# A change to a kernel

A Trainium2 kernel in raw Bass. Each change is traced through the code before it is run; then its result is given, and at the end why.

## The inputs

The reference program's inputs, by name, type and shape:

~~~text
x: float32 [1, 2048, 256]
ctx_1024: float32 [1, 1601, 256]
mask_BxSxS2_ik1: int32 [1, 2048, 1601]
L0_attn_wq: float32 [256, 256]
L0_attn_w_down: float32 [256, 128]
L0_attn_wk_up: float32 [128, 256]
L0_attn_wv_up: float32 [128, 256]
L0_attn_wo: float32 [256, 256]
L0_xattn_Wq: float32 [1024, 256]
L0_xattn_bq: float32 [1024]
L0_xattn_Wk: float32 [1024, 256]
L0_xattn_bk: float32 [1024]
L0_xattn_Wv: float32 [1024, 256]
L0_xattn_bv: float32 [1024]
L0_xattn_Wo: float32 [256, 1024]
L0_xattn_bo: float32 [256]
L0_ffn_weight: float32 [256, 256]
L0_ffn_ln_gamma: float32 [256]
L0_ffn_ln_beta: float32 [256]
~~~

## The kernel

This version passes the check below. Parts that the changes do not touch are left out, as marked.

~~~python
from contextlib import ExitStack
import concourse.bass as bass
from concourse import mybir
F32 = mybir.dt.float32
BF16 = mybir.dt.bfloat16
F32R = mybir.dt.float32r
I32 = mybir.dt.int32
U32 = mybir.dt.uint32
ALU = mybir.AluOpType
ACT = mybir.ActivationFunctionType
AX_X = mybir.AxisListType.X
ReduceOp = bass.bass_isa.ReduceOp
P = 128
T, E = 2048, 256
EC = E // P
H, D = 16, 16
HALF = D // 2
TILES = T // P
BLK = 512
NB = T // BLK
TPB = BLK // P
PAGE = 64
G = 4
NG = H // G
# ... lines 25 to 33 stand in the diff
STACK = SHIFTED + TPB
S2 = 1601
S2_TILES = -(-S2 // P)
S2_TAIL = S2 - (S2_TILES - 1) * P
DH = 1024
HC = DH // P
X_SCALE = float(DH) ** -0.5
X_FILL = -(2.0 ** 15) / X_SCALE
QB, FFN_EPS, FFN_LN_EPS = 128.0, 1e-5, 1e-3
# ... lines 43 to 68 stand in the diff
    return views
# ... lines 70 to 81 stand in the diff
        return ctx.enter_context(nc.sbuf_tensor(name, shape, dt))
# ... lines 83 to 105 stand in the diff
    w_lat = room[:, 512:512 + EC * P].rearrange("p (c e) -> p c e", c=EC)
    w_k, w_v, lat_t = room[:, 768:1024], room[:, 1024:1280], room[:, 1280:1280 + BLK]
    xn = attn
    stats = sb("stats", [P, TILES, 6])
# ... lines 110 to 114 left out
    warm = sb("warm", [P, P + BLK], F32R)
# ... lines 116 to 135 left out
    lat_ready = sem("lat_ready")
    lat_copied = sem("lat_copied")
    v_ready = sem("v_ready")
    v_copied = sem("v_copied")
# ... lines 140 to 155 stand in the diff
    s_ready = sem("s_ready")
    exp_done = sem("exp_done")
    pv_done = sem("pv_done")
    o_copied = sem("o_copied")
# ... lines 160 to 162 left out
    units = [max_units(b) for b in range(NB)]
    steps = [TPB * (b + 1) for b in range(NB)]
    order = [(b, g) for b in range(NB) for g in range(NG)]
    stream = []
    for k, (b, _) in enumerate(order):
# ... lines 168 to 171 left out
    def cut(k):
        if k + 2 >= len(order):
            return len(stream)
        b, g = order[k + 2]
        return stream.index(("unit", k + 2, 0)) + AHEAD[b][min(g, 1)] + 1
# ... lines 177 to 192 left out
        for at, (what, kk, n) in enumerate(parts[k + 1]):
# ... lines 194 to 196 left out
    def index(b, g):
        return g + NG * b
    def first_col(b, s):
        return max(0, s - TPB * b) * P
    def following(b, g):
        if g + 1 < NG:
            return b, g + 1
        return (b + 1, 0) if b + 1 < NB else None
    def groups(b, body):
        for g in range(NG):
            body(b, g)
    with nc.Block() as block:
        @block.sync
        def _(sp):
            x_tiles = io["x"].rearrange("(t p) e -> p t e", p=P)
            for tb in range(NB):
                tiles = slice(tb * TPB, (tb + 1) * TPB)
# ... lines 214 to 256 stand in the diff
                    src = io[source].rearrange("(c p) e -> p c e", p=P)[:, first:last, :]
                    sp.dma_start(into[name][:, :, 0:E], src).then_inc(prefetched, 16)
                sp.dma_start(into["ctx_t"], io["ctxT"].rearrange("(c p) s -> p c s", p=P)).then_inc(prefetched, 16)
                with nc.allow_non_contiguous_dma(reason="bias vectors by partition"):
                    for name, source in (("cw_q", "bq"), ("b_k", "bk"), ("b_v", "bv")):
                        src = io[source].rearrange("(c p o) -> p c o", p=P, o=1)
# ... lines 263 to 271 stand in the diff
            nc.gpsimd.memset(minus_half[:, :], -0.5).then_inc(const_ready, 1)
            nc.gpsimd.memset(eps[:, :], LN_EPS).then_inc(const_ready, 1)
            nc.gpsimd.memset(v_all[:, :, :, D:VW], 1.0).then_inc(const_ready, 1)
            pool.wait_ge(const_ready, 3)
            def norm(tb):
                tiles = slice(tb * TPB, (tb + 1) * TPB)
# ... lines 278 to 280 left out
                nc.gpsimd.tensor_tensor(rstd[:, tiles], var[:, tiles], minus_half[:, :], ALU.pow)\
                    .then_inc(rstd_done, 1)
            def rotate(tb):
                for u in range(4):
# ... lines 285 to 309 stand in the diff
                for k in range(TPB):
                    nc.vector.bn_stats(out=stats[:, tb * TPB + k, :], in_=x[:, tb * TPB + k, :])\
                        .then_inc(stats_done, 1)
# ... lines 313 to 315 left out
            def norm(tb):
                dve.wait_ge(rstd_done, tb + 1)
                for k in range(TPB):
                    t = tb * TPB + k
                    nc.vector.tensor_scalar(xn[:, t, :], x[:, t, :], mv[:, t, 0:1], rstd[:, t:t + 1],
                                            ALU.subtract, ALU.mult).then_inc(xn_ready, 1)
            def turn_by_angle(tb, s):
                dve.wait_ge(qk_ready, tb * 2 + s + 1)
                even, odd = qk_bank[s]
                for u, a, b in ((2 * s, cos, sin), (2 * s + 1, sin, cos)):
                    if tb:
                        dve.wait_ge(rot_done, (tb - 1) * 4 + u + 1)
                    nc.vector.tensor_tensor(prod_a[:, u, :], even, a[:, tb, :], ALU.mult).then_inc(prod_done, 1)
# ... lines 329 to 346 stand in the diff
            dve.wait_ge(x_loaded[1], 16)
            measure(1)
            norm(0)
            for tb in range(NB):
                if tb + 2 < NB:
                    dve.wait_ge(x_loaded[tb + 2], 16)
                    measure(tb + 2)
                if tb == 0:
# ... lines 355 to 367 stand in the diff
                    dve.wait_ge(m_ready, at + 1)
                    if what == "unit":
# ... lines 370 to 377 stand in the diff
                        if n == len(units[b]) - 1:
# ... lines 379 to 392 stand in the diff
                            dve.wait_ge(out_done, index(b, g))
                        view = bank.rearrange("p (r h w) -> p r h w", r=TPB, h=G)
                        nc.vector.reciprocal(rsum[:, :, :], view[:, :, :, D]).then_inc(rsum_done, 1)
                        dve.wait_ge(rsum_done, index(b, g) + 1)
                        dst = attn[:, TPB * b:TPB * (b + 1), g * G * D:(g + 1) * G * D]
                        nc.vector.tensor_tensor(dst.rearrange("p r (h d) -> p r h d", h=G), view[:, :, :, 0:D],
                                                rsum[:, :, :].unsqueeze(3).to_broadcast([P, TPB, G, D]),
                                                ALU.mult).then_inc(out_done, 1)
                        dve.wait_ge(out_done, index(b, g) + 1)
# ... lines 402 to 407 left out
        def _(act):
            nc.scalar.dma_start(w_q, io["wq"].rearrange("(c p) e -> p c e", p=P)).then_inc(w_loaded, 16)
            nc.scalar.dma_start(w_lat, io["w_down"].rearrange("(c p) e -> p c e", p=P)).then_inc(w_loaded, 16)
            nc.scalar.dma_start(w_k, io["wk_up"]).then_inc(w_loaded, 16)
            nc.scalar.dma_start(w_v, io["wv_up"]).then_inc(w_loaded, 16)
            for tb in range(NB):
                for name, tile in (("cos", cos), ("sin", sin)):
                    src = bass.AP(io[name].tensor, tb * BLK, [[T, HALF], [0, H], [1, BLK]])
                    nc.scalar.dma_start(tile[:, tb, :], src).then_inc(rope_loaded[tb], 16)
            def take(tb):
                for c in range(EC):
# ... lines 419 to 422 left out
                    nc.scalar.activation(xn_t[:, tb % 2, c, :], x_bank[c], ACT.Copy).then_inc(xt_copied, 1)
            def latent(tb):
                act.wait_ge(lat_ready, tb + 1)
                if tb:
                    act.wait_ge(qk_ready, tb * 2)
                    act.wait_ge(v_ready, tb * 2)
                nc.scalar.activation(lat_t, lat_bank, ACT.Copy).then_inc(lat_copied, 1)
            def values(tb, k):
                act.wait_ge(v_ready, tb * 2 + k + 1)
# ... lines 432 to 443 stand in the diff
                if tb + 1 < NB:
# ... lines 445 to 463 stand in the diff
                if n >= 2:
                    act.wait_ge(pv_done, n - 1)
                for h in range(G):
                    act.wait_ge(s_ready, n * G + h + 1)
# ... lines 468 to 487 stand in the diff
        @block.tensor
        def _(pe):
            def turn(tb):
# ... lines 491 to 498 left out
            def queries(tb):
                pe.wait_ge(xt_copied, tb * EC + EC)
                if tb:
                    pe.wait_ge(prod_done, tb * 8 - 4)
# ... lines 503 to 514 left out
            def keys(tb):
                pe.wait_ge(lat_copied, tb + 1)
                if tb:
                    pe.wait_ge(prod_done, tb * 8)
# ... lines 519 to 522 left out
            def values(tb):
                if tb:
                    pe.wait_ge(v_copied, tb * 2)
                for k in range(TPB):
                    last = nc.tensor.matmul(v_bank[k // 2][:, (k % 2) * E:(k % 2 + 1) * E],
                                            lat_t[:, k * P:(k + 1) * P], w_v, start=True, stop=True)
                    if k % 2:
                        last.then_inc(v_ready, 1)
            def maxima(entries):
                for what, b, g, n, at, since_last, bank in entries:
# ... lines 533 to 547 stand in the diff
                            last = nc.tensor.transpose(bank[:, r * P:(r + 1) * P], out_t[:, g, r * P:(r + 1) * P],
                                                       ident[:, :])
                        last.then_inc(m_ready, 1)
                        pe.wait_ge(m_ready, at + 1)
                        pe.sem_inc(o_turned, 1)
            def scores(b, g, s, h):
                n = s_base(b, g) + s
# ... lines 555 to 564 stand in the diff
                pe.wait_ge(exp_done, n * G + G)
                if s == 0:
                    pe.wait_ge(o_copied, index(b, g))
                for h in range(G):
                    last = nc.tensor.matmul(o_bank[32 * h:32 * h + VW, col:BLK], v_all[:, s, g * G + h, :],
                                            probs[:, s % 2, h, col:BLK], start=s == 0, stop=s == steps[b] - 1)
                last.then_inc(pv_done, 1)
            def group(b, g):
                entries = list(entries_of(b, g))
                pairs = [((b, g), s) for s in range(1, steps[b])]
                if following(b, g):
                    pairs.append((following(b, g), 0))
                weights = [BLK - first_col(where[0], s) for where, s in pairs]
                done = 0
                for i, (where, s) in enumerate(pairs):
                    if s == 0:
# ... lines 581 to 587 stand in the diff
                        maxima(entries[done:int(due)])
                        done = max(done, int(due))
                    weigh(b, g, s - 1 if s else steps[b] - 1)
# ... lines 591 to 593 left out
                if not following(b, g):
                    weigh(b, g, steps[b] - 1)
            pe.wait_ge(warm_ready, 1)
            for n in range(24):
                half = slice(n % 2 * 64, n % 2 * 64 + 54)
# ... lines 599 to 606 left out
            for tb in range(NB):
                if tb + 1 < NB:
                    turn(tb + 1)
                keys(tb)
                values(tb)
                if tb + 1 < NB:
                    latents(tb + 1)
                    queries(tb + 1)
# ... lines 615 to 625 stand in the diff
                if b + 1 < NB:
                    stack_in(b + 1)
                groups(b, group)
            maxima(entries_of(NB, 0))
def fold(nc, ctx, io, keep, psum):
    def sb(name, shape, dt=F32):
        return ctx.enter_context(nc.sbuf_tensor(name, shape, dt))
    def sem(name):
        return ctx.enter_context(nc.semaphore(name))
# ... lines 635 to 641 stand in the diff
    b_o = sb("b_o", [P, E])
    w_vo, ones = keep["w_vo"], keep["ones"]
    row_w = sb("row_w", [P, E + 1])
# ... lines 645 to 649 left out
    attn_t = sb("attn_t", [P, EC, BLK])
# ... lines 651 to 695 left out
    with nc.Block() as block:
        @block.sync
        def _(sp):
            sp.dma_start(b_o[:, :], bass.AP(io["bo"].tensor, 0, [[0, P], [1, E]])).then_inc(b_o_loaded, 16)
            sp.dma_start(ffn_w[:, :, :], io["ffn_w"].rearrange("(c p) e -> p c e", p=P)).then_inc(ffn_w_loaded, 16)
# ... lines 701 to 704 left out
            for h in range(2):
                sp.dma_start(keep["mask"][:, h, :], masks[h]).then_inc(keep["mask_loaded"][h], 16)
        @block.gpsimd
        def _(pool):
            nc.gpsimd.memset(eps[:, :], LN_EPS).then_inc(set_done, 1)
            nc.gpsimd.memset(minus_half[:, :], -0.5).then_inc(set_done, 1)
            nc.gpsimd.memset(ones[:, :], 1.0).then_inc(ones_set, 1)
# ... lines 712 to 725 left out
        def _(dve):
# ... lines 727 to 732 left out
            def norm(tb):
# ... lines 734 to 744 left out
                for k in range(TPB):
                    nc.vector.tensor_scalar(xn[:, k, :], x[:, tb * TPB + k, :], mv[:, k, 0:1], rstd[:, k:k + 1],
                                            ALU.subtract, ALU.mult).then_inc(xn_ready, 1)
# ... lines 748 to 779 left out
            nc.vector.tensor_tensor(w_tern[:, :, :], above[:, :, :], ffn_w[:, :, :], ALU.subtract).then_inc(tern_step, 1)
        @block.scalar
        def _(act):
            def take(n):
                act.wait_ge(w_ready, n + 1)
                bank = w_bank[n % 2]
                dst = {2: w_qk[:, 0, :], 3: w_qk[:, 1, :], 4: w_vo[:, 0, :], 5: w_vo[:, 1, :], 6: bias_c[:, :]}[n]
                last = nc.scalar.activation(dst, bank[:, 0:EC if n == 6 else E], ACT.Copy)
                last.then_inc(w_copied, 1)
            def turn_attn(tb):
                act.wait_ge(y_ready, tb * 2)
                for c in range(EC):
                    act.wait_ge(a_ready, tb * EC + c + 1)
                    nc.scalar.activation(attn_t[:, c, :], a_bank[c], ACT.Copy).then_inc(a_copied, 1)
            def turn_norm(tb):
                for c in range(EC):
                    act.wait_ge(n_ready, in_n.index(("norm", tb)) * EC + c + 1)
                    nc.scalar.activation(x2_t[:, c, tb, :], n_bank[c], ACT.Copy).then_inc(n_copied, 1)
            def query(tb):
                act.wait_ge(n_ready, in_n.index(("query", tb)) * EC + EC)
# ... lines 800 to 803 left out
            steps = {"turn": turn_attn, "norm": turn_norm, "query": query,
# ... lines 805 to 809 left out
        def _(pe):
# ... lines 811 to 814 left out
            def job(n):
# ... lines 816 to 819 left out
                bank, c = w_bank[n % 2], n % 2
# ... lines 821 to 854 left out
            def normed(tb):
                pe.wait_ge(xn_ready, tb * TPB + TPB)
                pe.wait_ge(n_copied, in_n.index(("norm", tb)) * EC)
# ... lines 858 to 862 left out
            def query(tb):
                pe.wait_ge(n_copied, in_n.index(("query", tb)) * EC)
# ... lines 865 to 870 left out
            def total(_):
# ... lines 872 to 874 left out
                nc.tensor.matmul(sum_at, ones[:, :], abs_sum[:, :], start=True, stop=True).then_inc(abs_everywhere, 1)
            steps = {"turn": turn, "output": output, "norm": normed, "query": query, "job": job, "sum": total}
            for what, n in ORDER:
                steps[what](n)
def cross(nc, ctx, io, keep, psum):
    def sb(name, shape, dt=F32):
        return ctx.enter_context(nc.sbuf_tensor(name, shape, dt))
    def sem(name):
        return ctx.enter_context(nc.semaphore(name))
    x, ident = keep["x"], keep["ident"]
    ctx_t, v_out = keep["ctx_t"], keep["v_out"]
# ... lines 886 to 888 left out
    zeros = sb("zeros_s2", [P, S2])
# ... lines 890 to 909 left out
    NCH = len(CHUNKS)
# ... lines 911 to 918 left out
    v_ready = sem("v_ready3")
# ... lines 920 to 954 left out
    with nc.Block() as block:
        @block.sync
        def _(sp):
            masks = io["mask"].rearrange("(t p) s -> t p s", p=P)
            with sp.Fori(0, PAIRS - 1) as k:
                for h in range(2):
                    sp.wait_ge(e_taken, 2 * k + h + 1)
                    sp.dma_start(mask[:, h, :], masks[2 * k + (h + 2)]).then_inc(mask_loaded[h], 16)
        @block.gpsimd
        def _(pool):
            nc.gpsimd.memset(zeros[:, :], 0.0).then_inc(set_done, 1)
# ... lines 966 to 984 left out
            def finish(i):
# ... lines 986 to 988 left out
                if isinstance(i, int):
                    row = x3[:, i, :]
                else:
                    row = x3[:, bass.ds(i, 1), :].rearrange("p o e -> p (o e)")
                nc.gpsimd.tensor_tensor(row, zg[:, :], beta[:, :], ALU.add).then_inc(xn3_done, 1)
# ... lines 994 to 1011 left out
        def _(dve):
# ... lines 1013 to 1023 left out
            def scale_row(i):
# ... lines 1025 to 1027 left out
                nc.vector.tensor_scalar(z[:, :], x[:, i, :], mv[:, 0:1], scale[:, :],
                                        ALU.subtract, ALU.mult).then_inc(z_done, 1)
# ... lines 1030 to 1033 left out
            def body(i, h, last):
                for n, (j, m) in enumerate(CHUNKS):
                    if n % 2:
                        rows = P if n < NCH - 1 else S2_TAIL
                        dve.wait_ge(y_ready, i)
                        dve.wait_ge(t_ready, i * NCH + n + 1)
                        nc.vector.tensor_copy(p_t[0:rows, j:j + m, :].rearrange("p j q -> p (j q)"),
                                              t_bank[n % 3][0:rows, 0:m * P]).then_inc(t_copied_v, 1)
# ... lines 1042 to 1066 left out
        def _(act):
            def prepare(i, h):
                act.wait_ge(e_ready, i - 1)
                src = queries[:, :, :, :].rearrange("p c b t -> p c (b t)")[:, :, bass.ds(i * P, P)]
                nc.scalar.activation(qc_t[:, h, :, :], src, ACT.Copy).then_inc(qc_copied, 1)
# ... lines 1072 to 1075 left out
            def body(i, h, last):
                if not isinstance(i, int) or i + 2 < TILES:
                    prepare(i + 2, h)
                for n, (j, m) in enumerate(CHUNKS):
                    if n % 2 == 0:
                        act.wait_ge(y_ready, i)
                        act.wait_ge(t_ready, i * NCH + n + 1)
                        nc.scalar.activation(p_t[:, j:j + m, :].rearrange("p j q -> p (j q)"),
                                             t_bank[n % 3][:, 0:m * P], ACT.Copy).then_inc(t_copied_a, 1)
# ... lines 1085 to 1087 left out
            for h in range(2):
                src = queries[:, :, 0, h * P:(h + 1) * P]
                nc.scalar.activation(qc_t[:, h, :, :], src, ACT.Copy).then_inc(qc_copied, 1)
            for n, tiles in enumerate(V_JOBS):
                act.wait_ge(v_ready, n + 1)
                for m, j in enumerate(tiles):
                    rows = keys_of(j)
# ... lines 1095 to 1099 left out
            for tb in range(NB):
                for c in range(EC):
                    act.wait_ge(x3_turned, tb * EC + c + 1)
                    nc.scalar.activation(x3_t[:, c, tb, :], x_bank[tb][c], ACT.Copy).then_inc(x3_copied, 1)
        @block.tensor
        def _(pe):
# ... lines 1106 to 1114 left out
            def body(i, h, last):
# ... lines 1116 to 1118 left out
                for n, (j0, m) in enumerate(CHUNKS):
                    if n == 3:
                        pe.wait_ge(t_copied_a, i * (NCH - NCH // 2) + 1)
                    for j in range(j0, j0 + m):
                        keys = P if j < S2_TILES - 1 else S2_TAIL
# ... lines 1124 to 1127 left out
                for n, (j0, m) in enumerate(CHUNKS):
# ... lines 1129 to 1132 left out
                    for j in range(j0, j0 + m):
                        keys = P if j < S2_TILES - 1 else S2_TAIL
# ... lines 1135 to 1138 left out
            for n, tiles in enumerate(V_JOBS):
# ... lines 1140 to 1146 left out
                last.then_inc(v_ready, 1)
# ... lines 1148 to 1162 left out
def feed(nc, ctx, io, keep, psum):
    def sb(name, shape, dt=F32):
        return ctx.enter_context(nc.sbuf_tensor(name, shape, dt))
    def sem(name):
        return ctx.enter_context(nc.semaphore(name))
# ... lines 1168 to 1170 left out
    ones, ident = keep["ones"], keep["ident"]
# ... lines 1172 to 1189 left out
    with nc.Block() as block:
        @block.sync
        def _(sp):
            out = io["out"].rearrange("(b t p) e -> b p t e", p=P, t=TPB)
            for tb in range(NB):
                sp.wait_ge(y_added, tb * TPB + TPB)
                sp.dma_start(out[tb], y[:, tb % 2, :, :]).then_inc(y_sent[tb % 2], 16)
            for n in range(2):
                sp.wait_ge(y_sent[n], 16 * NB // 2)
        @block.vector
        def _(dve):
# ... lines 1201 to 1230 left out
        def _(act):
# ... lines 1232 to 1238 left out
        def _(pe):
            pe.wait_ge(top_done, 1)
            nc.tensor.transpose(top_row, top[:, :], ident[:, :]).then_inc(top_turned, 1)
            pe.wait_ge(top_found, 1)
            nc.tensor.matmul(top_all, ones[0:1, :], top_1[:, :], start=True, stop=True).then_inc(top_everywhere, 1)
# ... lines 1244 to 1254 left out
def build(nc, io):
    with ExitStack() as outer:
        def sb(name, shape, dt=F32):
            return outer.enter_context(nc.sbuf_tensor(name, shape, dt))
        psum = outer.enter_context(nc.psum_tensor("psum", [P, 8 * BLK], F32))
        keep = {"x": sb("x_sb", [P, TILES, E]), "ident": sb("ident", [P, P])}
        with ExitStack() as own:
# ... lines 1262 to 1280 stand in the diff
            keep["mask"] = sbo("mask", [P, 2, S2], I32)
            keep["gamma_row"] = sbo("gamma_row", [P, E])
            keep["beta_row"] = sbo("beta_row", [P, E])
            keep["mask_loaded"] = [own.enter_context(nc.semaphore(f"mask_loaded{n}")) for n in range(2)]
            keep["rows_loaded"] = own.enter_context(nc.semaphore("rows_loaded"))
            keep["bias_c"] = sbo("bias_c", [P, EC])
            keep["v_out"] = sbo("v_out", [P, S2_TILES, E])
            keep["w_tern"] = sbo("w_tern", [P, EC, E])
            keep["beta"] = sbo("beta", [P, 1])
# ... lines 1290 to 1294 left out
            with ExitStack() as ctx:
                cross(nc, ctx, io, keep, psum)
            with ExitStack() as ctx:
                feed(nc, ctx, io, keep, psum)
def rope_tables():
    import numpy as np
    inv = 1.0 / 10000.0 ** (np.arange(0, D, 2, dtype=np.float32) / D)
    ang = np.outer(np.arange(T, dtype=np.float32), inv)
    return (np.ascontiguousarray(np.cos(ang).astype(np.float32).T),
            np.ascontiguousarray(np.sin(ang).astype(np.float32).T))
# ... lines 1305 to 1318 stand in the diff
           L0_xattn_Wq, L0_xattn_bq, L0_xattn_Wk, L0_xattn_bk, L0_xattn_Wv, L0_xattn_bv, L0_xattn_Wo, L0_xattn_bo,
           L0_ffn_weight, L0_ffn_ln_gamma, L0_ffn_ln_beta):
    import numpy as np
# ... lines 1322 to 1325 left out
    arrays = {
        "x": np.asarray(x)[0], "wq": even_then_odd(L0_attn_wq), "w_down": L0_attn_w_down,
        "wk_up": even_then_odd(L0_attn_wk_up),
        "wv_up": L0_attn_wv_up, "wo": L0_attn_wo, "cos": cos, "sin": sin,
        "ctxT": np.asarray(ctx_1024)[0].T, "mask": np.asarray(mask_BxSxS2_ik1)[0],
        "Wq": L0_xattn_Wq, "Wk": L0_xattn_Wk, "Wv": L0_xattn_Wv, "WoT": np.asarray(L0_xattn_Wo).T,
        "bq": L0_xattn_bq, "bk": L0_xattn_bk, "bv": L0_xattn_bv, "bo": L0_xattn_bo,
        "ident": np.eye(P, dtype=np.float32), "q_extra": q_extra, "k_extra": k_extra,
        "ffn_w": L0_ffn_weight, "gamma": L0_ffn_ln_gamma, "beta": L0_ffn_ln_beta,
    }
    arrays = {name: np.ascontiguousarray(a) for name, a in arrays.items()}
# ... lines 1337 to 1343 stand in the diff
    return got.results[0]["out"].reshape(1, T, E)
~~~

## The check

Each version is built for the chip and then run in the instruction-level simulator with its race detector on. The run must end, and the outputs must be finite and agree with the reference within bounds. A version can fail by a data race, a semaphore race, a deadlock, NaN or inf, wrong values, a read of memory that it has not written, or a refusal by the build. The simulator fills memory that was never written with NaN and refuses most reads of bytes that still belong to an earlier tile.

## Change 1, to the kernel above

~~~diff
--- before.py
+++ after.py
@@ -25,9 +25,13 @@
 VW = D + 1
 LN_EPS = 1e-5
 ATTN_SCALE = float(D) ** -0.5
-Q_PIECES = [0, 0, 0, 1, 1, 2]
-K_PIECES = [0, 1, 2, 0, 1, 0]
+Q_PIECES = [0, 0, 1]
+K_PIECES = [0, 1, 0]
+PIECES = 2
 COPIES = len(Q_PIECES)
+PAR = 2
+HP = H // PAR
+ROOM = P // PAR
 TERM_ROWS = D * COPIES
 SHIFT_ROWS = 2
 SHIFTED = TERM_ROWS + SHIFT_ROWS
@@ -43,26 +47,29 @@
 def banks(psum, first, n=1):
     return psum[:, first * BLK:(first + n) * BLK]
 def load_piece(dma, io, rows, s, b, n, loaded):
-    row = H * BLK
     piece = io["pieces"][s, b, n]
     for j in copies((Q_PIECES, K_PIECES)[s], n):
-        src = bass.AP(piece.tensor, piece.offset, [[row, D], [1, row]])
-        dst = rows[j:TERM_ROWS:COPIES, :, :].rearrange("p h t -> p (h t)")
-        dma.dma_start(dst, src).then_inc(loaded, 16)
+        for par in range(PAR):
+            src = bass.AP(piece.tensor, piece.offset + par * HP * BLK, [[H * BLK, D], [1, HP * BLK]]).bitcast(F32R)
+            at = par * ROOM
+            dst = rows[at + j:at + TERM_ROWS:COPIES, :, :].rearrange("p h t -> p (h t)")
+            dma.dma_start(dst, src).then_inc(loaded, 16)
 def copies(order_of, n):
     return [j for j, m in enumerate(order_of) if m == n]
 def load_extra_rows(dma, io, q_rows, k_rows, loaded):
     for name, rows in (("q_extra", q_rows), ("k_extra", k_rows)):
         table = io[name]
-        src = bass.AP(table.tensor, 0, [[BLK, STACK - TERM_ROWS], [0, H], [1, BLK]]).bitcast(BF16)
-        dma.dma_start(rows[TERM_ROWS:STACK, :, :], src).then_inc(loaded, 16)
+        src = bass.AP(table.tensor, 0, [[BLK, STACK - TERM_ROWS], [0, HP], [1, BLK]]).bitcast(F32R)
+        for par in range(PAR):
+            at = par * ROOM
+            dma.dma_start(rows[at + TERM_ROWS:at + STACK, :, :], src).then_inc(loaded, 16)
 def front_views(q_stacks):
     room = (("cw_q", HC, E + 1), ("wo", EC, E), ("b_k", HC, 1), ("b_v", HC, 1), ("cw_o", 5, E)), \
            (("cw_k", HC, E), ("cw_v", HC, E)), \
            (("ctx_t", EC, S2), ("cw_o_rest", HC - 5, E))
     views = {}
-    for stack, names in zip(q_stacks, room):
-        flat, at = stack[:, :, :].rearrange("p h t -> p (h t)").bitcast(F32), 0
+    for stack, names in zip(q_stacks[:NB - 1], room):
+        flat, at = stack[:, :, :].rearrange("p h t -> p (h t)"), 0
         for name, chunks, width in names:
             views[name] = flat[:, at:at + chunks * width].rearrange("p (c e) -> p c e", c=chunks)
             at += chunks * width
@@ -70,12 +77,14 @@
 TURN_LAG = 3
 AHEAD = [(10, 10), (14, 14), (18, 18), (24, 24)]
 def max_units(b):
-    units = [[(h, r, c, BLK, 0)] for c in range(b) for r in range(TPB) for h in range(G)]
+    heads = [(par, n) for n in range(G // PAR) for par in reversed(range(PAR))]
+    units = [[(par, n, r, c, BLK, 0)] for c in range(b) for r in range(TPB) for par, n in heads]
     for r in range(TPB):
         keys = P * (r + 1)
-        per = BLK // keys
-        per = per if G % per == 0 else 1
-        units += [[(h + n, r, b, keys, n * keys) for n in range(per)] for h in range(0, G, per)]
+        if G // PAR * keys <= BLK:
+            units += [[(par, n, r, b, keys, n * keys) for n in range(G // PAR)] for par in reversed(range(PAR))]
+        else:
+            units += [[(par, n, r, b, keys, 0)] for par, n in heads]
     return units
 def self_attention(nc, ctx, io, keep, psum):
     def sb(name, shape, dt=F32):
@@ -83,23 +92,22 @@
     def sem(name):
         return ctx.enter_context(nc.semaphore(name))
     x, ident, v_all, attn = keep["x"], keep["ident"], keep["v_all"], keep["attn"]
-    q_stack, k_stack = keep["q_stack"], keep["k_stack"]
+    q_stack, k_stack, q_room = keep["q_stack"], keep["k_stack"], keep["q_room"]
     probs = sb("probs", [P, 2, G, BLK])
     out_t = sb("out_t", [P, NG, BLK])
     part_max = sb("part_max", [P, G, TPB, NB])
     neg_max = sb("neg_max", [P, G * TPB])
-    shift = sb("shift", [G * TPB, SHIFT_ROWS, P], BF16)
+    neg_parts = sb("neg_parts", [P, PAR, SHIFT_ROWS, G // PAR * TPB], F32R)
+    shift = sb("shift", [PAR * SHIFT_ROWS * G // PAR * TPB, P], F32R)
     rsum = sb("rsum", [P, TPB, G])
     def whole(tile):
         return tile[:, :, :].rearrange("p h t -> p (h t)")
     half = 4 * BLK
-    rot, rest = (whole(q_stack[2]).bitcast(F32)[:, n * half:(n + 1) * half].rearrange("p (u t) -> p u t", u=4)
-                 for n in range(2))
-    prod_a, prod_b = (whole(q_stack[3]).bitcast(F32)[:, n * half:(n + 1) * half].rearrange("p (u t) -> p u t", u=4)
+    rot = whole(q_room[2])[:, 0:half].rearrange("p (u t) -> p u t", u=4)
+    xn_t = whole(q_room[2])[:, half:2 * half].rearrange("p (r c t) -> p r c t", r=2, c=EC)
+    prod_a, prod_b = (whole(q_room[3])[:, n * half:(n + 1) * half].rearrange("p (u t) -> p u t", u=4)
                       for n in range(2))
-    piece = [whole((k_stack[2], k_stack[2], k_stack[3])[n])[:, n % 2 * 2 * half:(n % 2 + 1) * 2 * half]
-             .rearrange("p (r u t) -> p r u t", r=2, u=4) for n in range(3)]
-    xn_t = whole(k_stack[3]).bitcast(F32)[:, half:2 * half].rearrange("p (r c t) -> p r c t", r=2, c=EC)
+    piece = [whole(k_stack[2 + n]).rearrange("p (r u t) -> p r u t", r=2, u=4) for n in range(PIECES)]
     cos, sin = (probs[:, n, :, :] for n in range(2))
     room = out_t[:, :, :].rearrange("p g t -> p (g t)")
     w_q = room[:, 0:EC * E].rearrange("p (c e) -> p c e", c=EC)
@@ -140,16 +148,15 @@
     qk_ready = sem("qk_ready")
     prod_done = sem("prod_done")
     rot_done = sem("rot_done")
-    rest_done = sem("rest_done")
-    piece_done = [sem(f"piece_done{n}") for n in range(3)]
-    piece_done_k = sem("piece_done_k")
-    piece_sent = [sem(f"piece_sent{n}") for n in range(3)]
+    piece_done = [sem(f"piece_done{n}") for n in range(PIECES)]
+    piece_sent = [sem(f"piece_sent{n}") for n in range(PIECES)]
     stack_loaded = [sem(f"stack_loaded{b}") for b in range(NB)]
     extra_loaded = [sem(f"extra_loaded{b}") for b in range(NB)]
     o_cleared = sem("o_cleared")
     m_ready = sem("m_ready")
     m_read = sem("m_read")
     neg_max_done = sem("neg_max_done")
+    neg_parts_done = sem("neg_parts_done")
     shift_done = sem("shift_done")
     shift_sent = sem("shift_sent")
     prefetched = sem("prefetched")
@@ -214,43 +221,16 @@
                 sp.dma_start(x[:, tiles, :], x_tiles[:, tiles, :]).then_inc(x_loaded[tb], 16)
                 if tb == 0:
                     sp.dma_start(ident[:, :], io["ident"]).then_inc(ident_loaded, 16)
-            for b in range(2):
-                load_extra_rows(sp, io, q_stack[b], k_stack[b], extra_loaded[b])
             def send(tb, n):
                 for s in range(2):
-                    if n == 2:
-                        sp.wait_ge((piece_done[2], piece_done_k)[s], tb * 2 + 2)
-                    else:
-                        sp.wait_ge(piece_done[n], tb * 4 + 2 * s + 2)
+                    sp.wait_ge(piece_done[n], tb * 4 + 2 * s + 2)
                     sp.dma_start(io["pieces"][s, tb, n].rearrange("u p t -> p u t"),
-                                 piece[n][:, tb % 2, 2 * s:2 * s + 2, :]).then_inc(piece_sent[n], 16)
-            def load(tb, n, which=(0, 1)):
-                sp.wait_ge(piece_sent[n], 32 * (tb + 1))
-                for s in which:
-                    load_piece(sp, io, (q_stack, k_stack)[s][tb], s, tb, n, stack_loaded[tb])
-            for tb in range(2):
-                send(tb, 0)
-                send(tb, 1)
-                load(tb, 0)
-                send(tb, 2)
-                load(tb, 1)
-                load(tb, 2)
-            for tb in range(2, NB):
-                for n in range(3):
+                                 piece[n][:, tb % 2, 2 * s:2 * s + 2, :].bitcast(F32)).then_inc(piece_sent[n], 16)
+            for tb in range(NB):
+                for n in range(PIECES):
                     send(tb, n)
-            sp.wait_ge(prod_done, 8 * NB)
-            sp.wait_ge(v_ready, 2 * NB)
-            for n in range(3):
-                sp.wait_ge(piece_sent[n], 32 * NB)
-            for b in range(2, NB):
-                load_extra_rows(sp, io, q_stack[b], k_stack[b], extra_loaded[b])
-            late = [(b, n, (s,)) for b in range(2, NB) for n, s in ((0, 0), (0, 1), (1, 0), (1, 1), (2, 0), (2, 1))]
-            for k in range(2 * NG):
-                sp.wait_ge(shift_sent, 16 * SHIFT_ROWS * (k + 1))
-                for b, n, which in late[len(late) * k // (2 * NG):len(late) * (k + 1) // (2 * NG)]:
-                    load(b, n, which)
             def prefetch():
-                into = front_views(keep["q_stack"])
+                into = front_views(keep["q_room"])
                 for name, source, first, last in (("wo", "wo", 0, EC), ("cw_q", "Wq", 0, HC), ("cw_k", "Wk", 0, HC),
                                                   ("cw_v", "Wv", 0, HC), ("cw_o", "WoT", 0, 5),
                                                   ("cw_o_rest", "WoT", 5, HC)):
@@ -263,9 +243,9 @@
                         dst = into[name][:, :, E:E + 1] if name == "cw_q" else into[name]
                         sp.dma_start(dst, src).then_inc(prefetched, 16)
             sp.wait_ge(pv_done, s_base(NB - 1, 0))
-            sp.wait_ge(shift_sent, 16 * SHIFT_ROWS * (NG * (NB - 1) + 2))
+            sp.wait_ge(shift_sent, 16 * PAR * (NG * (NB - 1) + 2))
             prefetch()
-            sp.wait_ge(shift_sent, 16 * SHIFT_ROWS * NG * NB)
+            sp.wait_ge(shift_sent, 16 * PAR * NG * NB)
             sp.wait_ge(prefetched, 16 * 10)
         @block.gpsimd
         def _(pool):
@@ -285,25 +265,47 @@
                     pool.wait_ge(prod_done, tb * 8 + 2 * u + 2)
                     if tb:
                         pool.wait_ge(piece_done[0], (tb - 1) * 4 + u + 1)
-                        pool.wait_ge(rest_done, (tb - 1) * 4 + u + 1)
+                        pool.wait_ge(piece_done[1], (tb - 1) * 4 + u + 1)
                     op = ALU.add if u % 2 else ALU.subtract
                     nc.gpsimd.tensor_tensor(rot[:, u, :], prod_a[:, u, :], prod_b[:, u, :], op).then_inc(rot_done, 1)
-            def last_piece(tb):
-                if tb >= 2:
-                    pool.wait_ge(piece_sent[2], 32 * (tb - 1))
-                for u in range(2):
-                    pool.wait_ge(rest_done, tb * 4 + u + 1)
-                    pool.wait_ge(piece_done[1], tb * 4 + u + 1)
-                    nc.gpsimd.tensor_tensor(piece[2][:, tb % 2, u, :], rest[:, u, :], piece[1][:, tb % 2, u, :],
-                                            ALU.subtract).then_inc(piece_done[2], 1)
+            def load(tb, n, which=(0, 1)):
+                pool.wait_ge(piece_sent[n], 32 * (tb + 1))
+                for s in which:
+                    load_piece(nc.gpsimd, io, (q_stack, k_stack)[s][tb], s, tb, n, stack_loaded[tb])
+            def send_shift(b, g):
+                pool.wait_ge(shift_done, index(b, g) + 1)
+                half, own = G // PAR, SHIFT_ROWS * G // PAR * TPB
+                for par in range(PAR):
+                    at = par * ROOM + TERM_ROWS
+                    dst = q_stack[b][at:at + SHIFT_ROWS, g * half:(g + 1) * half, :]
+                    src = shift[par * own:(par + 1) * own, :]
+                    nc.gpsimd.dma_start(dst, src).then_inc(shift_sent, 16)
             norm(0)
             norm(1)
             norm(2)
+            for b in range(2):
+                load_extra_rows(nc.gpsimd, io, q_stack[b], k_stack[b], extra_loaded[b])
             for tb in range(NB):
                 rotate(tb)
-                last_piece(tb)
                 if tb == 0:
                     norm(3)
+                if tb:
+                    for n in range(PIECES):
+                        if tb < NB - 1:
+                            load(tb - 1, n)
+            pool.wait_ge(prod_done, 8 * NB)
+            pool.wait_ge(v_ready, 2 * NB)
+            for n in range(PIECES):
+                pool.wait_ge(piece_sent[n], 32 * NB)
+            for b in range(2, NB):
+                load_extra_rows(nc.gpsimd, io, q_stack[b], k_stack[b], extra_loaded[b])
+            late = [(b, n, (s,)) for b in range(2, NB) for n in range(PIECES) for s in range(2)]
+            for k, (b, g) in enumerate(order):
+                send_shift(b, g)
+                if k < 2 * NG:
+                    pool.wait_ge(shift_sent, 16 * PAR * (k + 1))
+                    for into, n, which in late[len(late) * k // (2 * NG):len(late) * (k + 1) // (2 * NG)]:
+                        load(into, n, which)
         @block.vector
         def _(dve):
             def measure(tb):
@@ -329,18 +331,12 @@
                     nc.vector.tensor_tensor(prod_b[:, u, :], odd, b[:, tb, :], ALU.mult).then_inc(prod_done, 1)
             def remainder(tb):
                 for u in range(4):
-                    if tb and u < 2:
-                        dve.wait_ge(piece_done[2], (tb - 1) * 2 + u + 1)
+                    if tb >= 2 and u == 0:
+                        dve.wait_ge(piece_sent[1], 32 * (tb - 1))
                     dve.wait_ge(piece_done[0], tb * 4 + u + 1)
-                    nc.vector.tensor_tensor(rest[:, u, :], rot[:, u, :], piece[0][:, tb % 2, u, :],
-                                            ALU.subtract).then_inc(rest_done, 1)
-            def last_piece(tb):
-                for u in (2, 3):
-                    dve.wait_ge(piece_done[1], tb * 4 + u + 1)
-                    if tb >= 2:
-                        dve.wait_ge(piece_sent[2], 32 * (tb - 1))
-                    nc.vector.tensor_tensor(piece[2][:, tb % 2, u, :], rest[:, u, :], piece[1][:, tb % 2, u, :],
-                                            ALU.subtract).then_inc(piece_done_k, 1)
+                    nc.vector.tensor_tensor(piece[1][:, tb % 2, u, :], rot[:, u, :],
+                                            piece[0][:, tb % 2, u, :].bitcast(F32), ALU.subtract)\
+                        .then_inc(piece_done[1], 1)
             nc.vector.memset(warm[:, :].bitcast(F32), 0.5).then_inc(warm_ready, 1)
             dve.wait_ge(x_loaded[0], 16)
             measure(0)
@@ -355,13 +351,10 @@
                     norm(1)
                 dve.wait_ge(rope_loaded[tb], 32)
                 turn_by_angle(tb, 0)
-                if tb:
-                    last_piece(tb - 1)
                 turn_by_angle(tb, 1)
                 remainder(tb)
                 if tb + 2 < NB:
                     norm(tb + 2)
-            last_piece(NB - 1)
             nc.vector.memset(o_bank, 0.0).then_inc(o_cleared, 1)
             def maxima(entries):
                 for what, b, g, n, at, _, bank in entries:
@@ -370,8 +363,8 @@
                         if n == 0:
                             dve.wait_ge(neg_max_done, index(b, g))
                         unit = units[b][n]
-                        h, r, c, keys, _ = unit[0]
-                        m = len(unit)
+                        par, at_h, r, c, keys, _ = unit[0]
+                        m, h = len(unit), par * (G // PAR) + at_h
                         src = bank[:, 0:m * keys].rearrange("p (m k) -> p m k", m=m)
                         nc.vector.tensor_reduce(part_max[:, h:h + m, r, c:c + 1], src, axis=AX_X,
                                                 op=ALU.max).then_inc(m_read, 1)
@@ -379,14 +372,17 @@
                             dve.wait_ge(m_read, at + 1)
                             nc.vector.tensor_reduce(neg_max[:, :], part_max[:, :, :, 0:b + 1], axis=AX_X, op=ALU.max,
                                                     negate=True).then_inc(neg_max_done, 1)
+                            dve.wait_ge(neg_max_done, index(b, g) + 1)
+                            whole_max = neg_max[:, :].rearrange("p (v q) -> p v q", v=PAR)
+                            nc.vector.tensor_copy(neg_parts[:, :, 0, :], whole_max).then_inc(neg_parts_done, 1)
+                            dve.wait_ge(neg_parts_done, index(b, g) * 2 + 1)
+                            nc.vector.tensor_tensor(neg_parts[:, :, 1, :], whole_max,
+                                                    neg_parts[:, :, 0, :].bitcast(F32), ALU.subtract)\
+                                .then_inc(neg_parts_done, 1)
                     elif what == "turn":
-                        dve.wait_ge(shift_sent, index(b, g) * 16 * SHIFT_ROWS)
-                        rows = bank[0:G * TPB, 0:P]
-                        nc.vector.tensor_copy(shift[:, 0, :], rows).then_inc(shift_done, 1)
-                        dve.wait_ge(shift_done, index(b, g) * 2 + 1)
-                        nc.vector.tensor_tensor(shift[:, 1, :], rows, shift[:, 0, :],
-                                                ALU.subtract).then_inc(shift_done, 1)
-                        dve.wait_ge(shift_done, index(b, g) * 2 + 2)
+                        dve.wait_ge(shift_sent, index(b, g) * 16 * PAR)
+                        nc.vector.tensor_copy(shift[:, :], bank[0:shift.shape[0], 0:P]).then_inc(shift_done, 1)
+                        dve.wait_ge(shift_done, index(b, g) + 1)
                         dve.sem_inc(m_read, 1)
                     else:
                         if index(b, g):
@@ -432,12 +428,11 @@
                 src = v_bank[k].rearrange("p (n h d) -> p n h d", n=2, h=H)
                 first = tb * TPB + 2 * k
                 nc.scalar.activation(v_all[:, first:first + 2, :, 0:D], src, ACT.Copy).then_inc(v_copied, 1)
-            def cut(tb, n, u):
-                src, made = ((rot, rot_done), (rest, rest_done))[n]
+            def cut(tb, u):
                 if tb >= 2 and u == 0:
-                    act.wait_ge(piece_sent[n], 32 * (tb - 1))
-                act.wait_ge(made, tb * 4 + u + 1)
-                nc.scalar.activation(piece[n][:, tb % 2, u, :], src[:, u, :], ACT.Copy).then_inc(piece_done[n], 1)
+                    act.wait_ge(piece_sent[0], 32 * (tb - 1))
+                act.wait_ge(rot_done, tb * 4 + u + 1)
+                nc.scalar.activation(piece[0][:, tb % 2, u, :], rot[:, u, :], ACT.Copy).then_inc(piece_done[0], 1)
             take(0)
             latent(0)
             for tb in range(NB):
@@ -445,19 +440,12 @@
                     take(tb + 1)
                 values(tb, 0)
                 values(tb, 1)
-                cut(tb, 0, 0)
-                cut(tb, 0, 1)
+                cut(tb, 0)
+                cut(tb, 1)
                 if tb + 1 < NB:
                     latent(tb + 1)
-                cut(tb, 0, 2)
-                cut(tb, 0, 3)
-                for u in range(4):
-                    cut(tb, 1, u)
-            def send_shift(b, g):
-                act.wait_ge(shift_done, index(b, g) * 2 + 2)
-                for n in range(SHIFT_ROWS):
-                    dst = q_stack[b][TERM_ROWS + n:TERM_ROWS + n + 1, g * G:(g + 1) * G, :]
-                    nc.scalar.dma_start(dst, shift[:, n, :]).then_inc(shift_sent, 16)
+                cut(tb, 2)
+                cut(tb, 3)
             def step(b, g, s):
                 n = s_base(b, g) + s
                 col = first_col(b, s)
@@ -468,20 +456,14 @@
                     nc.scalar.activation(probs[:, s % 2, h, col:BLK], s_bank[h][:, col:BLK], ACT.Exp,
                                          scale=ATTN_SCALE).then_inc(exp_done, 1)
             def group(b, g):
-                late = g >= (NG - 2 if b == NB - 1 else NG - 1)
                 for s in range(1, steps[b]):
-                    if s == steps[b] - 2 and not late:
-                        send_shift(*following(b, g))
                     step(b, g, s)
                 if following(b, g):
-                    if late:
-                        send_shift(*following(b, g))
                     step(*following(b, g), 0)
                 act.wait_ge(pv_done, s_base(b, g) + steps[b])
                 if b:
                     act.wait_ge(o_turned, index(b, g) - NG + 1)
                 nc.scalar.activation(out_t[:, g, :], o_bank, ACT.Copy).then_inc(o_copied, 1)
-            send_shift(0, 0)
             step(0, 0, 0)
             for b in range(NB):
                 groups(b, group)
@@ -533,15 +515,16 @@
                     if since_last is not None:
                         pe.wait_ge(m_read, at + (1 - since_last))
                     if what == "unit":
-                        for h, r, c, keys, col in units[b][n]:
-                            out = bank[:, col:col + keys]
-                            rows = STACK if c == b else TERM_ROWS
-                            last = nc.tensor.matmul(out, q_stack[b][0:rows, g * G + h, r * P:(r + 1) * P],
-                                                    k_stack[c][0:rows, g * G + h, 0:keys], start=True, stop=True)
+                        for par, at_h, r, c, keys, col in units[b][n]:
+                            out, h = bank[:, col:col + keys], g * (G // PAR) + at_h
+                            rows = slice(par * ROOM, par * ROOM + (STACK if c == b else TERM_ROWS))
+                            last = nc.tensor.matmul(out, q_stack[b][rows, h, r * P:(r + 1) * P],
+                                                    k_stack[c][rows, h, 0:keys], start=True, stop=True)
                         last.then_inc(m_ready, 1)
                     elif what == "turn":
-                        pe.wait_ge(neg_max_done, index(b, g) + 1)
-                        nc.tensor.transpose(bank[0:G * TPB, 0:P], neg_max[:, :], ident[:, :]).then_inc(m_ready, 1)
+                        pe.wait_ge(neg_parts_done, index(b, g) * 2 + 2)
+                        parts_in = neg_parts[:, :, :, :].bitcast(F32).rearrange("p v n q -> p (v n q)")
+                        nc.tensor.transpose(bank[0:shift.shape[0], 0:P], parts_in, ident[:, :]).then_inc(m_ready, 1)
                     else:
                         pe.wait_ge(o_copied, index(b, g) + 1)
                         for r in range(TPB):
@@ -555,10 +538,11 @@
                 col = first_col(b, s)
                 if n:
                     pe.wait_ge(exp_done, (n - 1) * G + h + 1)
-                rows = STACK if s >= TPB * b else SHIFTED
+                rows = slice(h % PAR * ROOM, h % PAR * ROOM + (STACK if s >= TPB * b else SHIFTED))
+                at = g * (G // PAR) + h // PAR
                 nc.tensor.matmul(s_bank[h][:, col:BLK],
-                                 k_stack[s // TPB][0:rows, g * G + h, (s % TPB) * P:(s % TPB + 1) * P],
-                                 q_stack[b][0:rows, g * G + h, col:BLK], start=True, stop=True).then_inc(s_ready, 1)
+                                 k_stack[s // TPB][rows, at, (s % TPB) * P:(s % TPB + 1) * P],
+                                 q_stack[b][rows, at, col:BLK], start=True, stop=True).then_inc(s_ready, 1)
             def weigh(b, g, s):
                 n = s_base(b, g) + s
                 col = first_col(b, s)
@@ -581,7 +565,7 @@
                         due = max([done] + [n + 1 for n, e in enumerate(entries) if e[0] == "turn"])
                         maxima(entries[done:due])
                         done = due
-                        pe.wait_ge(shift_sent, (index(*where) + 1) * 16 * SHIFT_ROWS)
+                        pe.wait_ge(shift_sent, (index(*where) + 1) * 16 * PAR)
                     for h in range(G):
                         scores(*where, s, h)
                         due = len(entries) * (sum(weights[:i]) + weights[i] * (h + 1) / (G + 1)) // sum(weights)
@@ -615,11 +599,11 @@
             pe.wait_ge(o_cleared, 1)
             pe.wait_ge(v_copied, 2 * NB)
             def stack_in(b):
-                pe.wait_ge(extra_loaded[b], 32)
-                pe.wait_ge(stack_loaded[b], 16 * 2 * COPIES)
+                pe.wait_ge(extra_loaded[b], 32 * PAR)
+                pe.wait_ge(stack_loaded[b], 16 * 2 * PAR * COPIES)
             stack_in(0)
             maxima(entries_of(0, -1))
-            pe.wait_ge(shift_sent, 16 * SHIFT_ROWS)
+            pe.wait_ge(shift_sent, 16 * PAR)
             for h in range(G):
                 scores(0, 0, 0, h)
             for b in range(NB):
@@ -635,7 +619,7 @@
     x, attn, ident = keep["x"], keep["attn"], keep["ident"]
     ctx_t, w_qk, bias_c, v_out = keep["ctx_t"], keep["w_qk"], keep["bias_c"], keep["v_out"]
     x2_t, row_fill, w_tern = keep["x2_t"], keep["row_fill"], keep["w_tern"]
-    front = front_views(keep["q_stack"])
+    front = front_views(keep["q_room"])
     wo, cw_q, cw_k, cw_v = (front[name] for name in ("wo", "cw_q", "cw_k", "cw_v"))
     cw_o = [front["cw_o"][:, e, :] if e < 5 else front["cw_o_rest"][:, e - 5, :] for e in range(HC)]
     b_k, b_v = front["b_k"][:, :, 0], front["b_v"][:, :, 0]
@@ -1262,19 +1246,23 @@
             def sbo(name, shape, dt=F32):
                 return own.enter_context(nc.sbuf_tensor(name, shape, dt))
             keep["attn"] = sbo("attn", [P, TILES, E])
-            first_stacks = [sbo(f"q_stack{b}", [P, H, BLK], BF16) for b in range(NB - 1)]
+            with ExitStack() as same_place:
+                keep["q_room"] = [same_place.enter_context(nc.sbuf_tensor(f"q_room{b}", [P, HP, BLK], F32))
+                                  for b in range(NB - 1)]
+            first_stacks = [sbo(f"q_stack{b}", [P, HP, BLK], F32R) for b in range(NB - 1)]
             with ExitStack() as early:
                 def sbe(name, shape, dt=F32):
                     return early.enter_context(nc.sbuf_tensor(name, shape, dt))
                 keep["v_all"] = sbe("v_all", [P, TILES, H, VW])
-                keep["q_stack"] = first_stacks + [sbe(f"q_stack{NB - 1}", [P, H, BLK], BF16)]
-                keep["k_stack"] = [sbe(f"k_stack{b}", [P, H, BLK], BF16) for b in range(NB)]
+                with ExitStack() as same_place:
+                    keep["q_room"].append(same_place.enter_context(nc.sbuf_tensor("q_room3", [P, HP, BLK], F32)))
+                keep["q_stack"] = first_stacks + [sbe(f"q_stack{NB - 1}", [P, HP, BLK], F32R)]
+                keep["k_stack"] = [sbe(f"k_stack{b}", [P, HP, BLK], F32R) for b in range(NB)]
                 with ExitStack() as ctx:
                     self_attention(nc, ctx, io, keep, psum)
-            keep["q_stack"] = first_stacks
             keep["x2_t"] = sbo("x2_t", [P, EC, NB, BLK])
             keep["row_fill"] = sbo("row_fill", [P, TILES])
-            keep["ctx_t"] = front_views(keep["q_stack"])["ctx_t"]
+            keep["ctx_t"] = front_views(keep["q_room"])["ctx_t"]
             keep["w_qk"] = sbo("w_qk", [P, EC, E])
             keep["w_vo"] = sbo("w_vo", [P, EC, E])
             keep["ones"] = sbo("ones", [P, P])
@@ -1305,14 +1293,14 @@
 def even_then_odd(w):
     import numpy as np
     w = np.asarray(w)
-    return w.reshape(w.shape[0], H, HALF, 2).transpose(0, 3, 2, 1).reshape(w.shape)
+    return w.reshape(w.shape[0], HP, PAR, HALF, 2).transpose(0, 4, 3, 2, 1).reshape(w.shape)
 def extra_rows():
     import numpy as np
-    ones, big = 0x3F80, 0xF149
-    q, k = np.zeros((STACK - TERM_ROWS, BLK), np.uint16), np.zeros((STACK - TERM_ROWS, BLK), np.uint16)
-    k[:SHIFT_ROWS] = ones
+    big = np.float32(-2.0 ** 100)
+    q, k = np.zeros((STACK - TERM_ROWS, BLK), np.float32), np.zeros((STACK - TERM_ROWS, BLK), np.float32)
+    k[:SHIFT_ROWS] = 1.0
     for r in range(TPB):
-        q[SHIFT_ROWS + r, r * P:r * P + PAGE] = ones
+        q[SHIFT_ROWS + r, r * P:r * P + PAGE] = 1.0
         k[SHIFT_ROWS + r, r * P + PAGE:(r + 1) * P] = big
     return q, k
 def kernel(x, ctx_1024, mask_BxSxS2_ik1, L0_attn_wq, L0_attn_w_down, L0_attn_wk_up, L0_attn_wv_up, L0_attn_wo,
@@ -1337,7 +1325,7 @@
     nc = bacc.Bacc("TRN2", target_bir_lowering=False, num_devices=1)
     io = {name: nc.dram_tensor("in_" + name, a.shape, mybir.dt.from_np(a.dtype), kind="ExternalInput").ap()
           for name, a in arrays.items()}
-    io["pieces"] = nc.dram_tensor("pieces", (2, NB, 3, 2, P, BLK), BF16, kind="Internal").ap()
+    io["pieces"] = nc.dram_tensor("pieces", (2, NB, PIECES, 2, P, BLK), F32, kind="Internal").ap()
     io["out"] = nc.dram_tensor("out", (T, E), F32, kind="ExternalOutput").ap()
     build(nc, io)
     got = run_bass_kernel_spmd(nc, [{"in_" + name: a for name, a in arrays.items()}], core_ids=[0])
~~~

### Trace

1. Hunks in order.
- Constants: COPIES 3, PIECES 2, PAR 2, HP 8, ROOM 64, so TERM_ROWS 48, SHIFTED 50, STACK 54.
- `load_piece`, `load_extra_rows`: two partition halves, F32R destinations.
- `front_views`: reads the new F32 `q_room`.
- `max_units`: units carry a parity.
- Tiles: `neg_parts` is new and `shift` is [32, P]; `rot` and `xn_t` lie in room 2, the products in room 3, the pieces in `k_stack[2]` and `k_stack[3]`.
- Semaphores: `rest_done` and `piece_done_k` go, `neg_parts_done` comes.
- SP: only sends pieces, without loads between.
- Pool: takes loads, extra rows and `send_shift`.
- DVE: remainder goes straight into `piece[1]`; the maximum is split before the turn.
- ACT: `cut` handles piece 0 only, and `send_shift` is gone.
- PE: operands start at row 0 or 64.
- Build and host: aliased rooms, new weight order, F32 `pieces` in DRAM.

2. Do head positions agree? `even_then_odd` gives column eo*128 + half*16 + par*8 + hp, for head 2*hp + par. `load_piece` takes D rows of step H*BLK from offset par*HP*BLK, so one row holds hp 0..7 of one parity. `scores` uses half h%2 and column g*2 + h//2, giving head 4g+h; `weigh` reads `v_all[:, s, g * G + h, :]`. The cos table has one row per half, repeated over 16 heads. These agree.

3. Partition extents: the upper half uses 64+0..53, that is up to 117, and the stepped destination 64+j:112:3 gives 16 rows. Each stack is 8*512*4 = 16 KiB, equal to the earlier 16*512*2, so space is flat apart from small tiles. `piece[n]` needs 2*4*512 = 4096 floats, exactly a stack. `xn_t` needs 2*2*512 = 2048, the upper half of room 2.

4. Could row tiles 0 and 64 write one PSUM bank together? The Trainium skill states that this collides. A unit contains one parity only, and units that share a bank are separated by the `m_read` wait. Scores write `s_bank[h]`, whose parity is fixed by h. No meeting of the two tiles in one bank appears on the printed lines; the choice of maxima banks is left out.

5. Units for b=0: r=0 gives 2 units, r=1 gives 2 (2*256 = 512), r=2 gives 4, r=3 gives 4; total 12, so AHEAD 10 still falls inside. `part_max` row par*2+at_h matches `"p (v q) -> p v q"`. `neg_parts` flattens to v*16 + n*8 + q, 32 columns, and turns to 32 rows. `send_shift` copies 16 rows of 128 into 2 rows of 1024: 2048 elements each, in the same order.

6. Is `neg_parts` overwritten while PE turns it? The turn of a group comes before the next group's last unit (TURN_LAG 3 against 12). DVE waits `m_ready` of that turn before reaching that last unit. `neg_max` is covered by the same chain, and both reads after writes have waits, on `neg_max_done` and `neg_parts_done`. Shift reuse waits `index(b, g) * 16 * PAR`, so one group's two copies are complete before the next are issued.

7. F32R destinations: the skill's DMA material says a float32r destination always casts and a cast needs the GpSimd queue. Loads, extra rows and shifts are now issued by `nc.gpsimd`; the SP send bitcasts its source to F32 for an F32 destination. Legal.

8. Totals: `extra_loaded` gets 2 names * 2 halves * 16 = 64 = 32*PAR. `stack_loaded` gets (3+3)*2*16 = 192 = 16*2*2*3. Pool loads tb 0 at trip 1 and tb 1 at trip 2. `late` has 8 entries, one per k 0..7: stack 2 is complete after k=3, needed by `stack_in(2)` after groups(0); stack 3 after k=7, needed before groups(2). Both shifts are produced by then, so no cycle is visible.

9. Late overwrite: loads into stacks 2 and 3 follow `prod_done` 32, `v_ready` 8 and `piece_sent[n]` 128. Complete sends imply all cuts and remainders, hence all reads of `rot` and the products. Closed; 128 is the full total and admits only one meaning.

10. Do the intermediate `piece_sent` waits still have one meaning? Earlier SP issued `send(0, 0)`, then `load(0, 0)`, which waited `piece_sent[0]` 32 before `send(1, 0)`; likewise 64 before `send(2, 0)`. Those waits left SP with the loads. Now SP runs `for tb in range(NB): for n in range(PIECES): send(tb, n)`, waiting only on `piece_done`.

11. Values for n=0: send(0,0) issues two DMAs, +16 each. send(1,0), s=0, waits `piece_done[0]` 6, that is cuts (1,0) and (1,1). Those wait `rot_done` 5 and 6. Pool's rotate(1) waits `prod_done`, `piece_done[0]` and `piece_done[1]`, and no `piece_sent`. In `cut`, the wait on `piece_sent` starts only at tb 2. So nothing printed holds send(1,0) until send(0,0) has landed.

12. Pool's `load(0, 0)` waits `piece_sent[0]` 32 after rotate(1). At that time the two DMAs of send(0,0) and the first of send(1,0) may be outstanding. 16 from one of the former and 16 from the latter also make 32. ACT's `cut(2, 0)` waits the same 32 before overwriting slot 0; DVE's `remainder(2)` does so for `piece_sent[1]`. Could the SP queue order completions? The skill says completion is not FIFO per issuing engine, and that two DMAs in flight on one semaphore can satisfy a wait before the earlier has landed.

13. Does a later trip repair it? send(2,0) depends on cut(2,0), which passed the ambiguous 32. For 64, send(2,0) may likewise be in flight beside send(1,0) when Pool waits for load(1,0) and when cut(3,0) waits. Nothing closes it. The consequence would be reading unwritten or half-written DRAM `pieces`, or overwriting a source slot, though with usual timing an old send of 512 KiB finishes well before.

14. Weighing: the arithmetic, layout and totals hold. The fault met first is the `piece_sent` wait of 32, reachable by increments of different transfers; a data race on `pieces` or the piece slots is its consequence. The forecast is a semaphore race. The remaining doubt is whether the detector takes DMAs of one queue as ordered.

Verdict before the run: it fails with a semaphore race (chance of passing: 30 in 100).

### Result

The version failed with a semaphore race.

~~~text
SemaphoreRace: Pool (I-158) waits for semaphore $128 piece_sent0 >= 32, which can be met by SP (I-58) (incremented it to 16), SP (I-60) (incremented it to 32) and also by SP (I-60) (incremented it to 32), SP (I-66) (incremented it to 48): on hardware the wait may pass after either.
~~~

## Trying a fix

Step 12 of the trace found this: I-158 is Pool's `load(0, 0)` waiting for `piece_sent0` 32, I-58 and I-60 are `send(0, 0)`, and I-66 is the first DMA of `send(1, 0)`. Every `send` must first wait for the same piece's earlier sends.

~~~diff
--- before.py
+++ after.py
@@ -223,4 +223,6 @@
                     sp.dma_start(ident[:, :], io["ident"]).then_inc(ident_loaded, 16)
             def send(tb, n):
+                if tb:
+                    sp.wait_ge(piece_sent[n], 32 * tb)
                 for s in range(2):
                     sp.wait_ge(piece_done[n], tb * 4 + 2 * s + 2)
~~~

Each `send(tb, n)` now follows the whole count 32 * tb, so totals 32, 64 and 96 of both `piece_sent` semaphores have one meaning for Pool, ACT and DVE. The new waits need only DMAs that SP has already issued, so they add no cycle, and no count or space total changes. The other printed totals look closed: `shift_sent` is chained through DVE. What remains is a second fault hidden in the F32R layout or the aliased rooms. Chance of passing: 80 in 100.

The patched version passed the check.

The run confirms that ordering each `send` after the earlier sends of its piece closes the fault; the patched version was not run on a chip. The patch cures it and gives up the overlap of such sends. "Every `send` must first wait" is too strong: tb 0 has none to wait for, one semaphore per slot would also do, and `send(3, n)` already follows 64, while Pool reads 96 only after 128.

## Why change 1 failed

Two DMAs in flight on one semaphore can satisfy a wait before the first has landed. The message shows this rule, and the Trainium skill's DMA page, "DMA: Bandwidth & Descriptors", states it too. Before the change SP itself ran `load(0, 0)` before `send(1, 0)`, and `load(0, 1)` before `send(1, 1)`. Those waits left SP with the change, so a chip could load unwritten `pieces` or overwrite a slot still being sent (not run).

The trace in hindsight. The forecast was right. Steps 10 to 12 decided it: the lost SP waits, the missing order between `send(0, 0)` and `send(1, 0)`, and 16 + 16 = 32 from different transfers. Those steps hold. Recounted: `piece_done[0]` 6, `rot_done` 5 and 6, totals 64, 192 and 128, 12 units, 32 shift rows, 8 late entries. Steps 4 and 6 rest partly on left-out lines, the choice of maxima banks and the order of entries. The 512 KiB of step 13 is one DMA (128 * 2 * 512 * 4 bytes), and each `send` issues two. Its remark on usual timing is a guess that neither run tests. The result settles step 14's doubt for this wait: the checker does not take the increments of these SP DMAs on one semaphore as landing in queue order. The data race named there as a consequence is on the same waits, and the patched version passed without one.

To carry over. When a wait on a DMA semaphore leaves the engine that issues the transfers, as it does here with the loads, look at each remaining partial-total wait. A transfer on that semaphore that the wait does not count must be ordered after the wait, or after the transfers that it counts have fully landed, unless the waiting engine already knows, by its own wait or through a chain of waits, that a total which meets the wait has landed, as Pool reads 96 only after 128.
